# Graph-attention start-up, Q/K half staging and feed-forward weight loads: engine rebalancing, earlier mask work, direct SBUF-to-SBUF stacking

A Trainium2 kernel in Tile, reviewed for correctness before it was run.

## The reference

~~~python
import numpy as np
import jax
import jax.numpy as jnp
def _softmax(x, axis=-1):
    return jax.nn.softmax(x, axis=axis)
def _gelu(x):
    return jax.nn.gelu(x, approximate=True)
def _silu(x):
    return jax.nn.silu(x)
def _sigmoid(x):
    return jax.nn.sigmoid(x)
def _layernorm(x, axis=-1, eps=1e-5):
    m = jnp.mean(x, axis=axis, keepdims=True)
    v = jnp.var(x, axis=axis, keepdims=True)
    return (x - m) / jnp.sqrt(v + eps)
def _scatter_add(tgt, idx, src, axis=0):
    return tgt.at[idx].add(src)
def _segment_sum(src, seg, n):
    return jax.ops.segment_sum(src, seg, n)
kernel_name = 'mk_adj_seq_d2_adj_256_785318'
def setup_inputs(seed: int = 0):
    np.random.seed(seed)
    _w = jnp.asarray
    def _rec_inputs():
        import jax
        import jax.numpy as jnp
        _gk = jax.random.key(seed)
        x = -0.000929 + 1 * jax.random.normal(jax.random.fold_in(_gk, 1), (4096, 256), jnp.float32)
        _a = jax.random.bernoulli(jax.random.fold_in(_gk, 2), 0.00390625, (4096, 4096))
        _a = jnp.logical_or(_a, jnp.swapaxes(_a, -1, -2))
        _a = jnp.logical_or(_a, jnp.eye(4096, dtype=bool))
        adj = _a.astype(jnp.int32)
        return x, adj
    x, adj = _rec_inputs()
    def _L0_gnn_setup():
        import jax, jax.numpy as jnp
        import numpy as np
        NEG_INF = -9000000000000000.0
        LRELU_SLOPE = 0.2
        def _gat_layer(x, adj_mat, W, a):
            O = W.shape[-1]
            N = x.shape[0]
            Wh = jnp.einsum('nd,hdo->hno', x, W)
            src = jnp.einsum('hno,ho->hn', Wh, a[:, :O])
            dst = jnp.einsum('hno,ho->hn', Wh, a[:, O:])
            e = jax.nn.leaky_relu(src[:, :, None] + dst[:, None, :], LRELU_SLOPE)
            e = jnp.where(adj_mat[None, :, :] > 0, e, NEG_INF)
            alpha = jax.nn.softmax(e, axis=-1)
            out = jnp.einsum('hnm,hmo->hno', alpha, Wh)
            return jnp.transpose(out, (1, 0, 2)).reshape(N, -1)
        key = jax.random.key(seed)
        ks = jax.random.split(key, 6)
        N, D, H, O = (4096, 256, 8, 32)
        x = jax.random.normal(ks[0], (N, D), dtype=jnp.float32)
        adj_mat = jax.random.randint(ks[1], (N, N), 0, 2, dtype=jnp.int32)
        W1 = jax.random.normal(ks[2], (H, D, O), dtype=jnp.float32) * 0.1
        a1 = jax.random.normal(ks[3], (H, 2 * O), dtype=jnp.float32) * 0.1
        W2 = jax.random.normal(ks[4], (H, H * O, O), dtype=jnp.float32) * 0.1
        a2 = jax.random.normal(ks[5], (H, 2 * O), dtype=jnp.float32) * 0.1
        return {'x': x, 'adj_mat': adj_mat, 'W1': W1, 'a1': a1, 'W2': W2, 'a2': a2}
    _L0_gnn_all = _L0_gnn_setup()
    _L0_gnn_in = {k: v for k, v in _L0_gnn_all.items() if k in ('W1', 'a1', 'W2', 'a2', )}
    del _L0_gnn_all
    def _L1_gnn_setup():
        import jax, jax.numpy as jnp
        import numpy as np
        DIM = 256
        HEADS = 8
        DIM_FF = 1024
        N = 4096
        HEAD_DIM = DIM // HEADS
        SCALE = HEAD_DIM ** (-0.5)
        def layer_norm(x, gamma, beta, eps=1e-05):
            mu = jnp.mean(x, axis=-1, keepdims=True)
            var = jnp.var(x, axis=-1, keepdims=True)
            return (x - mu) * jax.lax.rsqrt(var + eps) * gamma + beta
        key = jax.random.key(seed)
        ks = jax.random.split(key, 8)
        x = jax.random.normal(ks[0], (N, DIM), dtype=jnp.float32)
        adj = jax.random.randint(ks[1], (N, N), 0, 2, dtype=jnp.int32)
        adj = adj.at[jnp.arange(N), jnp.arange(N)].set(1)
        s = 1.0 / np.sqrt(DIM)
        w_qkv = jax.random.normal(ks[2], (DIM, 3 * DIM), dtype=jnp.float32) * s
        w_proj = jax.random.normal(ks[3], (DIM, DIM), dtype=jnp.float32) * s
        b_proj = jnp.zeros((DIM,), jnp.float32)
        w1 = jax.random.normal(ks[4], (DIM, DIM_FF), dtype=jnp.float32) * s
        b1 = jnp.zeros((DIM_FF,), jnp.float32)
        w2 = jax.random.normal(ks[5], (DIM_FF, DIM), dtype=jnp.float32) / np.sqrt(DIM_FF)
        b2 = jnp.zeros((DIM,), jnp.float32)
        g1 = jnp.ones((DIM,), jnp.float32)
        be1 = jnp.zeros((DIM,), jnp.float32)
        g2 = jnp.ones((DIM,), jnp.float32)
        be2 = jnp.zeros((DIM,), jnp.float32)
        return {'x': x, 'adj': adj, 'w_qkv': w_qkv, 'w_proj': w_proj, 'b_proj': b_proj, 'w1': w1, 'b1': b1, 'w2': w2, 'b2': b2, 'g1': g1, 'be1': be1, 'g2': g2, 'be2': be2}
    _L1_gnn_all = _L1_gnn_setup()
    _L1_gnn_in = {k: v for k, v in _L1_gnn_all.items() if k in ('w_qkv', 'w_proj', 'b_proj', 'w1', 'b1', 'w2', 'b2', 'g1', 'be1', 'g2', 'be2', )}
    del _L1_gnn_all
    return {
        "x": x,
        "adj": adj,
        "L0_gnn_W1": _L0_gnn_in["W1"],
        "L0_gnn_a1": _L0_gnn_in["a1"],
        "L0_gnn_W2": _L0_gnn_in["W2"],
        "L0_gnn_a2": _L0_gnn_in["a2"],
        "L1_gnn_w_qkv": _L1_gnn_in["w_qkv"],
        "L1_gnn_w_proj": _L1_gnn_in["w_proj"],
        "L1_gnn_b_proj": _L1_gnn_in["b_proj"],
        "L1_gnn_w1": _L1_gnn_in["w1"],
        "L1_gnn_b1": _L1_gnn_in["b1"],
        "L1_gnn_w2": _L1_gnn_in["w2"],
        "L1_gnn_b2": _L1_gnn_in["b2"],
        "L1_gnn_g1": _L1_gnn_in["g1"],
        "L1_gnn_be1": _L1_gnn_in["be1"],
        "L1_gnn_g2": _L1_gnn_in["g2"],
        "L1_gnn_be2": _L1_gnn_in["be2"],
    }
def reference(x, adj, L0_gnn_W1, L0_gnn_a1, L0_gnn_W2, L0_gnn_a2, L1_gnn_w_qkv, L1_gnn_w_proj, L1_gnn_b_proj, L1_gnn_w1, L1_gnn_b1, L1_gnn_w2, L1_gnn_b2, L1_gnn_g1, L1_gnn_be1, L1_gnn_g2, L1_gnn_be2):
    import jax
    import jax.numpy as jnp
    def _L0_gnn_ref(x, adj_mat, W1, a1, W2, a2):
        import jax, jax.numpy as jnp
        import numpy as np
        NEG_INF = -9000000000000000.0
        LRELU_SLOPE = 0.2
        def _gat_layer(x, adj_mat, W, a):
            O = W.shape[-1]
            N = x.shape[0]
            Wh = jnp.einsum('nd,hdo->hno', x, W)
            src = jnp.einsum('hno,ho->hn', Wh, a[:, :O])
            dst = jnp.einsum('hno,ho->hn', Wh, a[:, O:])
            e = jax.nn.leaky_relu(src[:, :, None] + dst[:, None, :], LRELU_SLOPE)
            e = jnp.where(adj_mat[None, :, :] > 0, e, NEG_INF)
            alpha = jax.nn.softmax(e, axis=-1)
            out = jnp.einsum('hnm,hmo->hno', alpha, Wh)
            return jnp.transpose(out, (1, 0, 2)).reshape(N, -1)
        h = jax.nn.elu(_gat_layer(x, adj_mat, W1, a1)) + x
        out = jax.nn.elu(_gat_layer(h, adj_mat, W2, a2)) + h
        return out
    def _L1_gnn_ref(x, adj, w_qkv, w_proj, b_proj, w1, b1, w2, b2, g1, be1, g2, be2):
        import jax, jax.numpy as jnp
        import numpy as np
        DIM = 256
        HEADS = 8
        DIM_FF = 1024
        N = 4096
        HEAD_DIM = DIM // HEADS
        SCALE = HEAD_DIM ** (-0.5)
        def layer_norm(x, gamma, beta, eps=1e-05):
            mu = jnp.mean(x, axis=-1, keepdims=True)
            var = jnp.var(x, axis=-1, keepdims=True)
            return (x - mu) * jax.lax.rsqrt(var + eps) * gamma + beta
        n = x.shape[0]
        qkv = layer_norm(x, g1, be1) @ w_qkv
        qkv = qkv.reshape(n, 3, HEADS, HEAD_DIM)
        q, k, v = (qkv[:, 0], qkv[:, 1], qkv[:, 2])
        scores = jnp.einsum('nhd,mhd->hnm', q, k) * SCALE
        mask = (adj != 0)[None, :, :]
        scores = jnp.where(mask, scores, -jnp.inf)
        attn = jax.nn.softmax(scores, axis=-1)
        out = jnp.einsum('hnm,mhd->nhd', attn, v).reshape(n, DIM)
        x = x + out @ w_proj + b_proj
        h2 = layer_norm(x, g2, be2)
        ff = jax.nn.gelu(h2 @ w1 + b1) @ w2 + b2
        return x + ff
    x = _L0_gnn_ref(x, adj, L0_gnn_W1, L0_gnn_a1, L0_gnn_W2, L0_gnn_a2)
    x = _L1_gnn_ref(x, adj, L1_gnn_w_qkv, L1_gnn_w_proj, L1_gnn_b_proj, L1_gnn_w1, L1_gnn_b1, L1_gnn_w2, L1_gnn_b2, L1_gnn_g1, L1_gnn_be1, L1_gnn_g2, L1_gnn_be2)
    return x
~~~

## The kernel before

This version passed the check below.

Parts that the change does not touch are left out, as marked.

~~~python
from contextlib import ExitStack
import concourse.bass as bass
import concourse.tile as tile
from concourse import mybir
from concourse.masks import make_identity
from concourse._compat import with_exitstack
F32 = mybir.dt.float32
BF = mybir.dt.bfloat16
F16 = mybir.dt.float16
F8 = mybir.dt.float8e4
I32 = mybir.dt.int32
I8 = mybir.dt.int8
U8 = mybir.dt.uint8
U16 = mybir.dt.uint16
AF = mybir.ActivationFunctionType
ALU = mybir.AluOpType
AX = mybir.AxisListType
PSUM = bass.MemoryType.PSUM
DRAM = bass.MemoryType.DRAM
P = 128
BIG = 2.0**100
LRELU = 0.2
LN_EPS = 1e-5
# ... lines 24 to 45 left out
):
    nc = tc.nc
    N, D = x.shape
    H, _, O = gat_w1.shape
    F = w1.shape[1]
    NT = N // P
    DC = D // P
    FC = F // P
    NB = 512
    NNB = N // NB
    TB = NB // P
    MC = 8
    NMC = NT // MC
    HC = P // O
    VW = 3 * O
    SCALE = O**-0.5
    assert D == DC * P and H * O == D and O == 32 and H == 8
    const = ctx.enter_context(tc.tile_pool(name="const", bufs=1))
    feat = ctx.enter_context(tc.tile_pool(name="feat", bufs=1))
    dram = ctx.enter_context(tc.tile_pool(name="dram", bufs=1, space=DRAM))
    v_rows = dram.tile([N, N], BF, name="v_rows")
    v_cols = dram.tile([NNB, P, NT, NB], BF, name="v_cols")
    x_spill = dram.tile([NNB, P, DC, NB], F32, name="x_spill")
    feat_a = feat.tile([P, DC, N], F32, name="feat_a")
    feat_b = feat.tile([P, DC, N], F32, name="feat_b")
    ident = const.tile([P, P], BF, name="ident")
    make_identity(nc, ident)
    ident_f = const.tile([P, P], F32, name="ident_f")
    make_identity(nc, ident_f)
    KR = 2 * H + 1
    select = const.tile([P, H + 1, P], BF, name="select")
# ... lines 77 to 84 left out
    shift = const.tile([P, N], BF, name="shift")
    nc.gpsimd.memset(shift, 0.0)
    x_nat = feat_b.rearrange("p c n -> p (c n)").rearrange("p (t d) -> p t d", d=D)
    with tc.tile_pool(name="ps_x", bufs=4, space=PSUM) as ps_x:
        for q in range(NT // 4):
# ... lines 90 to 93 left out
            for c in range(DC):
                pt = ps_x.tile([P, NB], F32, name="pt")
# ... lines 96 to 105 left out
    def to_rows(dst, cols, k, ps_pool):
        for q in range(NT // 8):
            pr = ps_pool.tile([KR, 8, P], BF, name="pr", tag="turn")
# ... lines 109 to 111 left out
    def load_rows(pool, t, first):
        v = pool.tile([P, N], BF, name="v")
# ... lines 114 to 121 left out
    def load_cols(pool, nb, outside):
        chunks = []
        for k in range(NMC):
            b = pool.tile([P, MC, NB], BF, name="bias")
# ... lines 126 to 129 left out
    def row_peaks(peak, t, v, score, ps_pool, pool):
        part = pool.tile([P, H, NNB], F32, name="part")
        for w in range(NNB):
            cols = slice(w * NB, (w + 1) * NB)
            for hp in range(H // 2):
                ps = ps_pool.tile([P, 2, NB], F32, name="ps_peak")
# ... lines 136 to 141 left out
    def shift_rows(peak, tops, ps_pool, pool):
        cols = pool.tile([P, NT, KR], BF, name="shift_cols")
        neg = pool.tile([P, NT, H], F32, name="neg")
# ... lines 145 to 157 left out
    def new_values(pool, name):
        v_sb = pool.tile([P, NT, VW * H // 2], F32, name=name)
# ... lines 160 to 171 left out
    def gat_layer(src_t, dst_t, w, a, first):
        with ExitStack() as layer:
            prep = layer.enter_context(tc.tile_pool(name="prep", bufs=1))
            w_ext = prep.tile([P, DC, D + 2 * H], F32, name="w_ext")
# ... lines 176 to 180 left out
            a_sb = prep.tile([P, H, 2, O], F32, name="a_sb")
# ... lines 182 to 185 left out
            wa = prep.tile([P, H, O], F32, name="wa")
# ... lines 187 to 197 left out
            terms = prep.tile([P, NT, 2 * H], F32, name="terms")
            steep = prep.tile([P, NT, H], F32, name="steep")
            mean = prep.tile([P, DC], F32, name="mean")
            with ExitStack() as scope:
                rows = scope.enter_context(tc.tile_pool(name="rows", bufs=3))
                work = scope.enter_context(tc.tile_pool(name="peak_work", bufs=2))
                once = scope.enter_context(tc.tile_pool(name="peak_once", bufs=1))
                ps_t = scope.enter_context(tc.tile_pool(name="ps_t", bufs=2, space=PSUM))
                ps_p = scope.enter_context(tc.tile_pool(name="ps_p", bufs=3, space=PSUM))
                peak = once.tile([P, NT, H], F32, name="peak")
                for t in range(NT):
                    pw = ps_t.tile([P, 2 * H], F32, name="pw", tag="turn")
# ... lines 210 to 221 left out
                dst_cols = once.tile([P, NT, 2 * H], BF, name="dst_cols")
                dst_rows = once.tile([P, N], BF, name="dst_rows")
# ... lines 224 to 231 left out
                for t in range(NT):
                    v = load_rows(rows, t, first)
                    if first:
                        if t % 2 == 0:
                            stage = work.tile([P, NT, 2 * P], BF, name="stage")
                        for q in range(NT // 8):
                            pt = ps_t.tile([P, 8, P], BF, name="pv", tag="turn")
# ... lines 239 to 249 left out
                low = once.tile([P, NT, H], F32, name="low")
                top = once.tile([P, NT, H], F32, name="top")
# ... lines 252 to 256 left out
            vals = layer.enter_context(tc.tile_pool(name="vals", bufs=1))
            biases = layer.enter_context(tc.tile_pool(name="biases", bufs=5))
            work = layer.enter_context(tc.tile_pool(name="gat_work", bufs=2))
            tail = layer.enter_context(tc.tile_pool(name="gat_tail", bufs=1))
            ps_s = layer.enter_context(tc.tile_pool(name="ps_s", bufs=2, space=PSUM))
            ps_a = layer.enter_context(tc.tile_pool(name="ps_a", bufs=2, space=PSUM))
            ps_m = layer.enter_context(tc.tile_pool(name="ps_m", bufs=2, space=PSUM))
            v_sb = new_values(vals, "v_sb")
            for t in range(NT):
                pv = ps_m.tile([P, NB], F32, name="misc")
# ... lines 267 to 275 left out
            total = tail.tile([P, DC], F32, name="total")
            nc.vector.tensor_reduce(total, src_t, AX.X, ALU.add)
            for c in range(DC):
                pm = ps_m.tile([P, NB], F32, name="misc")
# ... lines 280 to 288 left out
            for nb in range(NNB):
                cols = slice(nb * NB, (nb + 1) * NB)
                chunks = load_cols(biases, nb, ALU.is_le)
                pe = ps_m.tile([P, NB], F32, name="misc")
                nc.tensor.matmul(pe, select[:, H, :], shift[:, cols], start=True, stop=True)
                empty = work.tile([P, NB], F32, name="empty")
                nc.scalar.copy(empty, pe)
                for c in range(DC):
                    num = tail.tile([P, NB], F32, name="num")
                    den = tail.tile([P, NB], F32, name="den")
                    for hp in range(c * HC // 2, (c + 1) * HC // 2):
                        slope = work.tile([P, 2, NB], F32, name="slope")
                        for j in range(2):
                            h = 2 * hp + j
                            pr = ps_m.tile([P, NB], F32, name="misc")
# ... lines 304 to 314 left out
                        av = ps_a.tile([P, NB], F32, name="av")
                        for mt in range(NT):
                            ps = ps_s.tile([P, 2, NB], F32, name="ps")
                            e = work.tile([P, 2, NB], F32, name="e", bufs=4)
# ... lines 319 to 367 left out
                    below = tail.tile([P, NB], F32, name="below")
# ... lines 369 to 384 left out
    wts = ctx.enter_context(tc.tile_pool(name="wts", bufs=1))
    vals = ctx.enter_context(tc.tile_pool(name="t_vals", bufs=1))
    ln = ctx.enter_context(tc.tile_pool(name="ln", bufs=1))
    def by_feature(src, n, name):
        t = wts.tile([P, n], F32, name=name)
# ... lines 390 to 398 left out
    b2_sb = wts.tile([1, D], F32, name="b2_sb")
    nc.sync.dma_start(b2_sb, b2.rearrange("(o d) -> o d", o=1))
    wp_sb = wts.tile([P, DC, D], F32, name="wp_sb")
    nc.sync.dma_start(wp_sb, w_proj.rearrange("(c p) e -> p c e", p=P))
    w1_sb = wts.tile([P, DC, F], F32, name="w1_sb")
    nc.sync.dma_start(w1_sb, w1.rearrange("(c p) f -> p c f", p=P))
    w2_sb = wts.tile([P, FC, D], F32, name="w2_sb")
    nc.sync.dma_start(w2_sb, w2.rearrange("(c p) e -> p c e", p=P))
    ones = wts.tile([1, P], F32, name="ones")
    nc.vector.memset(ones, 1.0)
    avg = wts.tile([P, P], F32, name="avg")
    nc.vector.memset(avg, 1.0 / D)
    eps = wts.tile([P, 1], F32, name="eps")
    nc.vector.memset(eps, LN_EPS)
    def layer_norm(xs, gamma, beta, ps_pool):
        pm = ps_pool.tile([P, NB], F32, name="misc")
        for c in range(DC):
            nc.tensor.matmul(pm, avg, xs[:, c, :], start=(c == 0), stop=(c == DC - 1))
        cen = ln.tile([P, DC, NB], F32, name="cen")
        res = ln.tile([P, DC, NB], F32, name="res")
# ... lines 419 to 421 left out
        pq = ps_pool.tile([P, NB], F32, name="misc")
        for c in range(DC):
            nc.tensor.matmul(pq, avg, res[:, c, :], start=(c == 0), stop=(c == DC - 1))
        dev = ln.tile([P, NB], F32, name="dev")
# ... lines 426 to 439 left out
    with tc.tile_pool(name="qkv_w", bufs=1) as qkv_w, tc.tile_pool(
        name="ps_q", bufs=4, space=PSUM
    ) as ps_q:
        wq_sb = qkv_w.tile([P, DC, 3 * D], F32, name="wq_sb")
        nc.sync.dma_start(wq_sb, w_qkv.rearrange("(c p) e -> p c e", p=P))
        for nb in range(NNB):
# ... lines 446 to 448 left out
            for s, to in ((0, q_t), (1, k_t)):
                for c in range(DC):
                    pq = ps_q.tile([P, NB], F32, name="misc")
# ... lines 452 to 463 left out
            for t in range(TB):
                pv = ps_q.tile([P, NB], F32, name="misc")
# ... lines 466 to 476 left out
    with ExitStack() as scope:
        rows = scope.enter_context(tc.tile_pool(name="t_rows", bufs=3))
        work = scope.enter_context(tc.tile_pool(name="t_peak_work", bufs=2))
        once = scope.enter_context(tc.tile_pool(name="t_peak_once", bufs=1))
        ps_p = scope.enter_context(tc.tile_pool(name="t_ps_p", bufs=3, space=PSUM))
        ps_t = scope.enter_context(tc.tile_pool(name="t_ps_t", bufs=2, space=PSUM))
        peak = once.tile([P, NT, H], F32, name="t_peak")
# ... lines 484 to 495 left out
        top = once.tile([P, NT, H], F32, name="t_top")
        nc.vector.tensor_scalar(top, peak, -0.5 * BIG, None, op0=ALU.max)
        shift_rows(peak, top, ps_t, once)
    biases = ctx.enter_context(tc.tile_pool(name="t_biases", bufs=4))
    work = ctx.enter_context(tc.tile_pool(name="t_work", bufs=2))
    tail = ctx.enter_context(tc.tile_pool(name="t_tail", bufs=1))
    ps_s = ctx.enter_context(tc.tile_pool(name="t_ps_s", bufs=2, space=PSUM))
    ps_a = ctx.enter_context(tc.tile_pool(name="t_ps_a", bufs=2, space=PSUM))
    ps_m = ctx.enter_context(tc.tile_pool(name="t_ps_m", bufs=2, space=PSUM))
    for nb in range(NNB):
        cols = slice(nb * NB, (nb + 1) * NB)
        chunks = load_cols(biases, nb, ALU.is_equal)
        att = ln.tile([P, DC, NB], F32, name="att", tag="cen")
        res = tail.tile([P, DC, NB], F32, name="xres")
        nc.sync.dma_start(res, x_spill[nb])
        for c in range(DC):
            den = ln.tile([P, NB], F32, name="t_den", tag="dev")
            for hp in range(c * HC // 2, (c + 1) * HC // 2):
                av = ps_a.tile([P, NB], F32, name="av")
                for mt in range(NT):
                    ps = ps_s.tile([P, 2, NB], F32, name="ps")
# ... lines 517 to 541 left out
                    e = work.tile([P, 2, NB], F32, name="e")
# ... lines 543 to 547 left out
        for c in range(DC):
            pp = ps_m.tile([P, NB], F32, name="misc")
# ... lines 550 to 561 left out
        HB = NB // 2
        for u in range(2):
            hid = tail.tile([P, FC, HB], F32, name="hid")
            for f in range(FC):
                ph = ps_m.tile([P, NB], F32, name="misc")
# ... lines 567 to 577 left out
            for t in range(HB // P):
                at = u * HB + t * P
                po = ps_m.tile([P, NB], F32, name="misc")
# ... lines 581 to 597 left out
                o_sb = work.tile([P, D], F32, name="o_sb")
                nc.vector.tensor_copy(o_sb, po[:, :D])
                nc.sync.dma_start(out[nb * NB + at : nb * NB + at + P, :], o_sb)
DST_MAX = 5.1
R_MAX = 1e13
VALUE_MAX = 12.0
GAT_DEN_MIN = 1e-5
UP = 32.0
class Checks:
    def __init__(self, nc, pool, n):
        self.nc = nc
        self.ok = pool.tile([P, n], F32, name="checks")
# ... lines 610 to 614 left out
    def below(self, pool, values, bound):
        top = pool.tile([P, 1], F32, name="check_top", tag="check_top")
# ... lines 617 to 621 left out
    def above(self, pool, values, bound):
        low = pool.tile([values.shape[0], 1], F32, name="check_low", tag="check_low")
# ... lines 624 to 629 left out
TILES = ((8, 8, 8, 8), (8, 8, 8, 8))
def block_starts(tiles):
    return [sum(tiles[:i]) for i in range(len(tiles))]
class Rows:
    def __init__(self, nc, blocks, tiles):
        self.nc, self.blocks, self.tiles = nc, blocks, tiles
    def load(self, to, at, cols=slice(None)):
        end = at + to.shape[1]
        for block, start, n in zip(self.blocks, block_starts(self.tiles), self.tiles):
# ... lines 639 to 655 left out
):
    nc = tc.nc
    N = adj.shape[0]
    H, D, O = weights[0][0].shape
    DC = D // P
    NT = N // P
    NL = len(weights)
    STARTS = [block_starts(tiles) for tiles in TILES]
    BT = max(max(tiles) for tiles in TILES)
    W = BT * P
    HB = 512
    NW = W // HB
    G = 4
    PER = HB // P
    NG = NT // G
    V1 = O + 1
    VW = 2 * V1
    BW = 6 * VW
    dram = ctx.enter_context(tc.tile_pool(name="g_dram", bufs=1, space=DRAM))
    s_d = [dram.tile([H, N], F32, name=f"s_d{l}") for l in range(NL)]
    keep = ctx.enter_context(tc.tile_pool(name="g_keep", bufs=1))
    some = ctx.enter_context(tc.tile_pool(name="g_some", bufs=2))
    mask_p = ctx.enter_context(tc.tile_pool(name="g_mask", bufs=10))
    stage_p = ctx.enter_context(tc.tile_pool(name="g_stage", bufs=2))
    rows_p = ctx.enter_context(tc.tile_pool(name="g_rows", bufs=2))
    t_p = ctx.enter_context(tc.tile_pool(name="g_t", bufs=3))
    s_p = ctx.enter_context(tc.tile_pool(name="g_s", bufs=2))
    ep = ctx.enter_context(tc.tile_pool(name="g_ep", bufs=1))
    ps = ctx.enter_context(tc.tile_pool(name="g_ps", bufs=1, space=PSUM))
    ident = keep.tile([P, P], BF, name="g_ident")
    make_identity(nc, ident)
    ident_f = keep.tile([P, P], F32, name="g_ident_f")
    make_identity(nc, ident_f)
    ident_h = keep.tile([P, P], F16, name="g_ident_h")
    nc.vector.tensor_copy(ident_h, ident)
    vst = [keep.tile([P, G, H, 2 * VW], F16, name=f"vst{q}") for q in range(NG)]
    def turn_bank(shape, dtype):
        return ps.tile(shape, dtype, name="turn", tag="turn", bufs=2)
    spare = []
    def spare_bank():
        spare.append(0)
        return ps.tile([P, 512], F32, name=f"bank{(len(spare) - 1) % 6}")
    tiny = keep.tile([P, 2], F16, name="g_tiny")
    nc.vector.memset(tiny, 2.0**-10)
    nc.vector.tensor_scalar(tiny, tiny, 2.0**-10, None, op0=ALU.mult)
    once = keep.tile([P, P], F8, name="g_once")
    nc.scalar.activation(once, ident, AF.Identity, saturate=False)
# ... lines 703 to 705 left out
    bits = rows_p.tile([P, P], F16, name="g_rows")
    seen = keep.tile([P, 3], F32, name="g_seen")
# ... lines 708 to 719 left out
    def mask_load(nb, c, i):
        r = rows_p.tile([P, 2, G * P], I32, name="g_adj", bufs=3)
# ... lines 722 to 727 left out
    def mask_clip(nb, c, i):
        v = rows_p.tile([P, G * P, 2], F8, name="adj_8", bufs=6)
# ... lines 730 to 740 left out
    def mask_turn(nb, c, i):
        if i == 0:
            pool, name = (mask_p, "mask") if nb == 0 else (stage_p, "stage")
            built[nb, c] = pool.tile([P, NW, G, HB], F8, name=name)
# ... lines 745 to 757 left out
    def mask_fetch(l, nb, c):
        b = mask_p.tile([P, NW, G, HB], F8, name="mask")
# ... lines 760 to 769 left out
    def weights_of(l):
        w, a = weights[l]
        L = Layer()
        L.w_ext = keep.tile([P, DC, D + 2 * H], F32, name="g_w_ext")
# ... lines 774 to 778 left out
        a_sb = ep.tile([P, H, 2, O], F32, name="ev_narrow")
# ... lines 780 to 782 left out
        wa = ep.tile([P, DC, H, O], F32, name="e_x")
# ... lines 784 to 795 left out
        L.terms = keep.tile([P, 2, NT, H], F32, name=f"g_terms{l}")
        L.negd = L.terms[:, 1]
        L.r = keep.tile([P, NT, H], F32, name=f"g_r{l}")
        L.tops = keep.tile([P, NT], F32, name=f"g_tops{l}")
        L.ft = {}
        layers.append(L)
    def rows_ahead(l, q):
        if q < NG:
            coming_rows[l, q] = rows_p.tile([P, G, D], F32, name="g_rows")
            rows[l].load(coming_rows[l, q], G * q)
    def preparation(l, q, bank):
        L = layers[l]
        held = {}
        def features(c):
            if c == 0:
                L.ft[q] = stage_p.tile([P, DC, HB], F32, name="g_ft", tag="stage")
            pt = bank()
            for t in range(G):
                nc.tensor.transpose(
                    pt[:, t * P : (t + 1) * P], coming_rows[l, q][:, t, c * P : (c + 1) * P], ident_f
                )
            nc.scalar.copy(L.ft[q][:, c, :], pt)
            if c == DC - 1:
                del coming_rows[l, q]
                if l == 0 or q + 1 != NG - 2:
                    rows_ahead(l, q + 1)
        def values(t):
            at = G * q + t
            pv = bank()
            for c in range(DC):
                nc.tensor.matmul(
                    pv[:, : D + 2 * H],
                    L.ft[q][:, c, t * P : (t + 1) * P],
                    L.w_ext[:, c, :],
# ... lines 830 to 832 left out
            nc.vector.tensor_copy(
                L.terms[:, :, at, :], pv[:, D : D + 2 * H].rearrange("p (k h) -> p k h", k=2)
            )
            big = some.tile([P, 2, H], F32, name="g_big")
            for i, scale in enumerate((-1.0, -LRELU)):
                nc.scalar.activation(big[:, i, :], L.negd[:, at, :], AF.Exp, scale=scale)
            nc.scalar.activation(L.r[:, at, :], L.terms[:, 0, at, :], AF.Exp, scale=LRELU - 1.0)
            nc.vector.tensor_reduce(
                L.tops[:, at : at + 1], pv[:, :D], AX.X, ALU.max, apply_absolute_value=True
            )
            prod = held[t] = some.tile([P, H, 2, V1], F32, name="g_prod")
            by_head = big.rearrange("p i h -> p h i").unsqueeze(3)
            nc.vector.tensor_tensor(
                prod[:, :, :, :O],
                pv[:, :D].rearrange("p (h o) -> p h o", o=O).unsqueeze(2).to_broadcast([P, H, 2, O]),
                by_head.to_broadcast([P, H, 2, O]),
                op=ALU.mult,
            )
            nc.vector.tensor_scalar(prod[:, :, :, O:], by_head, UP, None, op0=ALU.mult)
        def split(t):
            part = held.pop(t).rearrange("p h i v -> p h (i v)")
            halves = vst[q][:, t].rearrange("p h (k v) -> p h k v", k=2)
            nc.scalar.copy(halves[:, :, 0, :], part)
            nc.gpsimd.tensor_tensor(halves[:, :, 1, :], part, halves[:, :, 0, :], op=ALU.subtract)
        def term_rows():
            pr = bank()[: G * H, :P]
            nc.tensor.transpose(
                pr, L.terms[:, 0, G * q : G * (q + 1)].rearrange("p t h -> p (t h)"), ident_f
            )
            sr = some.tile([G * H, P], F32, name="g_sr")
            nc.scalar.copy(sr, pr)
            for t in range(G):
                at = (G * q + t) * P
                nc.sync.dma_start(s_d[l][:, at : at + P], sr[t * H : (t + 1) * H])
        steps = [lambda c=c: features(c) for c in range(DC)]
        for t in range(G):
            steps.append(lambda t=t: values(t))
            if t > 0:
                steps.append(lambda t=t: split(t - 1))
        return steps + [term_rows, lambda: split(G - 1)]
    def check_values(l):
        L = layers[l]
# ... lines 875 to 884 left out
    def s_fetch(l, nb, p):
        s_b = s_p.tile([P, 2, W], F32, name="s_b")
# ... lines 887 to 891 left out
    def compare(i):
        l, nb, p, g = groups[i]
        L, s_b = layers[l], s_of[l, nb, p]
        t8 = s8[i] = t_p.tile([P, 2, NW, G, HB], F8, name="t8")
# ... lines 896 to 912 left out
    def pair_end(l, nb, p, ev):
        L = layers[l]
# ... lines 915 to 923 left out
        def block(name, last):
            return ep.tile([P, BT, 2, last], F32, name=name)[:, :n]
# ... lines 926 to 945 left out
        def step_divide():
            y = held["y"]
            checks.above(ep, y[:, :, :, O].rearrange("p t j -> p (t j)"), GAT_DEN_MIN)
            inv = ep.tile([P, BT, 2], F32, name="e_inv")[:, :n]
# ... lines 950 to 1002 left out
    def fetches(i):
        l, nb, p, g = groups[i]
        if g == 2:
            nxt = (l, nb, p + 1) if p + 1 < H // 2 else (l, nb + 1, 0)
            if nxt[1] < len(TILES[l]):
                s_of[nxt] = s_fetch(*nxt)
        if g == 5 and l + 1 < NL and nb + 1 == len(TILES[l]) and p + 1 == H // 2:
            s_of[l + 1, 0, 0] = s_fetch(l + 1, 0, 0)
        if p + 1 == H // 2 and following(l, nb):
            for c in ((0, 1), (), (2,), (3,), (4,), (5,), (6,), (7,))[g]:
                mask_fetch(*following(l, nb), c)
    def begin():
        rows_ahead(0, 0)
        weights_of(0)
        load_ahead(3)
        units = own[: 2 * 2 * NW]
        for q in range(2):
            for k, step in enumerate(preparation(0, q, spare_bank)):
                step()
                if q == 1 and k in (2, 4, 6, 8):
                    mask_clip(*units[k // 2 - 1])
        s_of[0, 0, 0] = s_fetch(0, 0, 0)
        for k, u in enumerate(units):
            mask_turn(*u)
            if k + 4 < len(units):
                mask_clip(*units[k + 4])
            else:
                mask_clip(*turns[0][k + 4 - len(units)])
        for i in range(2):
            for step in compare(i):
                step()
    ev = acc = None
    ordered = {mybir.EngineType.PE, mybir.EngineType.Activation, mybir.EngineType.DVE}
    ctx.enter_context(tc.manual_schedule(engines=ordered))
    begin()
    for i, (l, nb, p, g) in enumerate(groups):
        if l + 1 < NL and nb == 1 and p == 0 and g == NG - 1:
            weights_of(l + 1)
        fetches(i)
        side = []
        def beside(steps, since, until):
            for k, step in enumerate(steps):
                side.append((since + (until - since) * (k + 0.5) / len(steps), step))
        made = prepared.get(i)
        if i + 1 in prepared and prepared[i + 1][0] > 0:
            if prepared[i + 1][1] in (0, NG - 2):
                rows_ahead(*prepared[i + 1])
# ... lines 1050 to 1065 left out
        if g == 0:
            banks = -(-2 * tiles // 3)
            acc = [ps.tile([P, 512], F32, name=f"bank{k}") for k in range(banks)]
# ... lines 1069 to 1077 left out
        if g == NG - 1:
            ev = (
                ep.tile([P, 2 * BT, 2 * VW], F32, name="ev_broad"),
                ep.tile([P, BT, VW], F32, name="ev_narrow"),
# ... lines 1082 to 1126 left out
DEN_MIN = 1e-20
DEN_MAX = 1e20
# ... lines 1129 to 1147 left out
):
    nc = tc.nc
    N, D = out.shape
    DC = D // P
    F = w1.shape[1]
    FC = F // P
    NT = N // P
    NB = 512
    NNB = N // NB
    TB = NB // P
    MC = 8
    HC = 4
    O = P // HC
    SCALE = O**-0.5
    QI = HC * NB // P
    NQ = NNB * DC
    dram = ctx.enter_context(tc.tile_pool(name="u_dram", bufs=1, space=DRAM))
    half_d = dram.tile([2, 2, DC, P, N], F16, name="half_d")
    den_d = dram.tile([NQ, HC, NB], F32, name="den_d")
    inv_d = dram.tile([NQ, HC, NB], F32, name="inv_d")
    att_d = dram.tile([DC, P, N], F32, name="att_d")
    wts = ctx.enter_context(tc.tile_pool(name="u_wts", bufs=1))
    def by_feature(src, n, name):
        t = wts.tile([P, n], F32, name=name)
        with nc.allow_non_contiguous_dma(reason="one small vector"):
            nc.sync.dma_start(t, src.rearrange("(c p) -> p c", p=P))
        return t
    g1_sb = by_feature(g1, DC, "u_g1")
    be1_sb = by_feature(be1, DC, "u_be1")
    g2_sb = by_feature(g2, DC, "u_g2")
    be2_sb = by_feature(be2, DC, "u_be2")
    b1_sb = by_feature(b1, FC, "u_b1")
    ones = wts.tile([P, O], F32, name="u_ones")
    nc.vector.memset(ones, 1.0)
    eps = wts.tile([P, 1], F32, name="u_eps")
    nc.vector.memset(eps, LN_EPS)
    ident_f = wts.tile([P, P], F32, name="u_ident")
    make_identity(nc, ident_f)
    dens = wts.tile([P, NQ, QI], F32, name="u_dens")
    def normed(xs, ln):
        mean = ln.tile([P, TB], F32, name="ln_mean")
        nc.vector.tensor_reduce(mean, xs, AX.X, ALU.add)
        nc.vector.tensor_scalar(mean, mean, -1.0 / D, None, op0=ALU.mult)
        square = ln.tile([P, D], F32, name="ln_square")
        dev = ln.tile([P, TB], F32, name="ln_dev")
# ... lines 1193 to 1199 left out
        res = ln.tile([P, TB, D], F32, name="ln_rows")
# ... lines 1201 to 1210 left out
    def turned(res, gamma, beta, ln, ps_pool):
        hn = ln.tile([P, DC, NB], F32, name="ln_cols")
        for c in range(DC):
            pt = ps_pool.tile([P, NB], F32, name="misc")
            for t in range(TB):
                nc.tensor.transpose(
                    pt[:, t * P : (t + 1) * P], res[:, t, c * P : (c + 1) * P], ident_f
                )
            nc.scalar.activation(
# ... lines 1220 to 1222 left out
                bias=beta[:, c : c + 1],
                scale=gamma[:, c : c + 1],
            )
        return hn
    with ExitStack() as scope:
        vals = scope.enter_context(tc.tile_pool(name="u_vals", bufs=1))
        k_st = vals.tile([P, DC * HC, N], F16, name="u_k")
        v_sb = vals.tile([P, NT, D], F32, name="u_v")
        blocks = scope.enter_context(tc.tile_pool(name="u_blocks", bufs=2))
        masks = scope.enter_context(tc.tile_pool(name="u_masks", bufs=5))
        block_tiles = {}
        def stack(to, i, order, cols):
            for a, kind in enumerate(order):
                first = half_d[i, kind, 0, 0:1, cols]
                nc.sync.dma_start(
                    to[a * O : (a + 1) * O],
                    spread(first, [[N, O], [O * N, DC * HC], [1, NB]]),
                )
        def load_queries(nb):
            q_st = blocks.tile([P, DC * HC, NB], F16, name="u_q")
            stack(q_st, 0, (0, 1, 0, 1), slice(nb * NB, (nb + 1) * NB))
            block_tiles[nb] = q_st, []
        def load_chunk(nb, k):
            b = masks.tile([P, MC, NB], U8, name="u_mask")
# ... lines 1247 to 1251 left out
        with ExitStack() as qkv:
            qkv_w = qkv.enter_context(tc.tile_pool(name="u_qkv_w", bufs=1))
            some = qkv.enter_context(tc.tile_pool(name="u_qkv", bufs=2))
            ln = qkv.enter_context(tc.tile_pool(name="u_ln", bufs=2))
            lnc = qkv.enter_context(tc.tile_pool(name="u_lnc", bufs=2))
            hv = qkv.enter_context(tc.tile_pool(name="u_hv", bufs=3))
            ps_q = qkv.enter_context(tc.tile_pool(name="u_ps_q", bufs=8, space=PSUM))
            wq_sb = qkv_w.tile([P, DC, 3 * D], F32, name="u_wq")
            nc.sync.dma_start(wq_sb, w_qkv.rearrange("(c p) e -> p c e", p=P))
            def ready(nb):
                xs = some.tile([P, TB, D], F32, name="u_x")
# ... lines 1263 to 1266 left out
            for nb in range(NNB):
                cols = slice(nb * NB, (nb + 1) * NB)
                hn = across
                if nb + 2 < NNB:
                    standing[nb + 2] = ready(nb + 2)
                if nb + 1 < NNB:
                    across = turned(standing.pop(nb + 1), g1_sb, be1_sb, lnc, ps_q)
                for i in (1, 0):
                    halves = hv.tile([P, 2, DC, NB], F16, name="u_halves")
                    for c in range(DC):
                        pq = ps_q.tile([P, NB], F32, name="misc")
                        for k in range(DC):
# ... lines 1279 to 1284 left out
                            )
                        nc.scalar.copy(halves[:, 0, c, :], pq)
                        nc.vector.tensor_tensor(
                            halves[:, 1, c, :], pq, halves[:, 0, c, :], op=ALU.subtract
                        )
                    for kind in range(2):
                        nc.sync.dma_start(
                            half_d[i, kind, :, :, cols].rearrange("c p n -> p c n"),
                            halves[:, kind],
                        )
                for t in range(TB):
                    pv = ps_q.tile([P, NB], F32, name="misc")
                    for k in range(DC):
                        nc.tensor.matmul(
                            pv[:, :D],
                            hn[:, k, t * P : (t + 1) * P],
                            wq_sb[:, k, 2 * D : 3 * D],
                            start=(k == 0),
                            stop=(k == DC - 1),
                        )
                    nc.scalar.copy(v_sb[:, nb * TB + t, :], pv[:, :D])
                for b in (nb - 1,) if nb + 1 < NNB else (nb - 1, nb):
                    if b >= 0:
                        at = slice(b * NB, (b + 1) * NB)
                        stack(k_st[:, :, at], 1, (0, 0, 1, 1), at)
                    if b == 0:
                        load_queries(0)
                if 2 <= nb < 2 + NT // MC:
                    load_chunk(0, nb - 2)
        work = scope.enter_context(tc.tile_pool(name="u_work", bufs=10))
        tail = scope.enter_context(tc.tile_pool(name="u_tail", bufs=1))
        ps_s = scope.enter_context(tc.tile_pool(name="u_ps_s", bufs=3, space=PSUM))
        ps_a = scope.enter_context(tc.tile_pool(name="u_ps_a", bufs=1, space=PSUM))
        sums_of = {}
        later = []
        def weights(nb, c, mt, u):
            q_st, chunks = block_tiles[nb]
            mask = chunks[mt // MC][:, mt % MC, :].unsqueeze(1).to_broadcast([P, 2, NB])
            ps = ps_s.tile([P, 2, NB], F32, name="u_ps")
            for j in range(2):
                h = c * HC + 2 * u + j
                nc.tensor.matmul(
                    ps[:, j, :],
                    k_st[:, h, mt * P : (mt + 1) * P],
                    q_st[:, h, :],
                    start=True,
# ... lines 1331 to 1333 left out
            e = work.tile([P, 2, NB], F32, name="u_e")
            nc.vector.scalar_tensor_tensor(e, mask, 0.0, ps, op0=ALU.not_equal, op1=ALU.mult)
            return e
        def four(to, lefts, es, start, stop):
            for j in range(HC):
                nc.tensor.matmul(
# ... lines 1340 to 1345 left out
        def weigh(nb, c, mt, es):
            if mt == 0:
                sums_of["av"] = ps_a.tile([P, NB], F32, name="u_av")
# ... lines 1349 to 1351 left out
            if mt == NT - 1:
                num = tail.tile([P, NB], F32, name="u_num", bufs=2)
                nc.scalar.copy(num, sums_of["av"])
                sums_of[nb, c] = num
        def total(nb, c, mt, both):
            if mt == 1:
                sums_of["dn"] = ps_a.tile([P, NB], F32, name="u_dn")
# ... lines 1359 to 1361 left out
        def quad_end(nb, c):
            at = nb * DC + c
            cols = slice(nb * NB, (nb + 1) * NB)
            den = tail.tile([P, NB], F32, name="u_den")
# ... lines 1366 to 1370 left out
            def step_invert():
                inv = tail.tile([P, QI], F32, name="u_inv")
                nc.vector.reciprocal(inv, dens[:, at, :])
                nc.sync.dma_start(spread(inv_d[at], [[QI, P], [1, QI]]), inv)
            def step_spread():
                wide = tail.tile([P, NB], F32, name="u_wide")
# ... lines 1377 to 1392 left out
        for i in range(len(units) + 5):
# ... lines 1394 to 1402 left out
            if i < len(units):
                es_of[i].append(weights(*units[i], 1))
                if i % 2 == 1:
                    both_of[i] = []
                    for u in range(HC // 2):
                        both = work.tile([P, 2, NB], F32, name="u_both", bufs=6)
                        nc.gpsimd.tensor_tensor(both, es_of[i - 1][u], es_of[i][u], op=ALU.add)
                        both_of[i].append(both)
            if i >= 5 and i % 2 == 1:
                total(*units[i - 4], both_of.pop(i - 4))
            if i % 2 == 0 and later:
                later.pop(0)()
        while later:
            later.pop(0)()
    with ExitStack() as scope:
        big = scope.enter_context(tc.tile_pool(name="u_big", bufs=1))
        ln = scope.enter_context(tc.tile_pool(name="u_ln2", bufs=2))
        tail = scope.enter_context(tc.tile_pool(name="u_ff", bufs=2))
        ps_m = scope.enter_context(tc.tile_pool(name="u_ps_m", bufs=8, space=PSUM))
        wp_sb = big.tile([P, DC, D], F32, name="u_wp")
        nc.sync.dma_start(wp_sb, w_proj.rearrange("(c p) e -> p c e", p=P))
        def by_row(src, name):
            t = big.tile([P, D], F32, name=name)
            nc.sync.dma_start(t, spread(src, [[0, P], [1, D]]))
            return t.unsqueeze(1).to_broadcast([P, TB, D])
        bp_sb = by_row(b_proj, "u_bp")
        b2_sb = by_row(b2, "u_b2")
        w1_sb = big.tile([P, DC, F], F32, name="u_w1")
        nc.sync.dma_start(w1_sb, w1.rearrange("(c p) f -> p c f", p=P))
        w2_sb = big.tile([P, FC, D], F32, name="u_w2")
        nc.sync.dma_start(w2_sb, w2.rearrange("(c p) e -> p c e", p=P))
        inside = big.tile(list(dens.shape), F32, name="u_inside")
# ... lines 1435 to 1437 left out
        def projected(nb):
            res = tail.tile([P, TB, D], F32, name="u_xres")
            rows.load(res, nb * TB)
            att = tail.tile([P, DC, NB], F32, name="u_att")
            nc.sync.dma_start(
                att, att_d[:, :, nb * NB : (nb + 1) * NB].rearrange("c p n -> p c n")
            )
            nc.gpsimd.tensor_tensor(res, res, bp_sb, op=ALU.add)
            for t in range(TB):
                pp = ps_m.tile([P, NB], F32, name="misc")
                for k in range(DC):
                    nc.tensor.matmul(
                        pp[:, :D],
                        att[:, k, t * P : (t + 1) * P],
                        wp_sb[:, k, :],
                        start=(k == 0),
                        stop=(k == DC - 1),
                    )
                nc.vector.tensor_tensor(res[:, t, :], res[:, t, :], pp[:, :D], op=ALU.add)
            res_n = normed(res, ln)
            nc.gpsimd.tensor_tensor(res, res, b2_sb, op=ALU.add)
            return res, res_n
        res, res_n = projected(0)
        hn = turned(res_n, g2_sb, be2_sb, ln, ps_m)
        for nb in range(NNB):
            more = nb + 1 < NNB
            if more:
                res_next, res_n = projected(nb + 1)
            hid = tail.tile([P, FC, NB], F32, name="u_hid")
            for f in range(FC):
                ph = ps_m.tile([P, NB], F32, name="misc")
                for k in range(DC):
                    nc.tensor.matmul(
                        ph,
                        w1_sb[:, k, f * P : (f + 1) * P],
                        hn[:, k, :],
                        start=(k == 0),
# ... lines 1475 to 1479 left out
            if more:
                hn = turned(res_n, g2_sb, be2_sb, ln, ps_m)
            for t in range(TB):
                at = t * P
                po = ps_m.tile([P, NB], F32, name="misc")
# ... lines 1485 to 1509 left out
):
    nc = tc.nc
    N, D = x.shape
    flags = ctx.enter_context(tc.tile_pool(name="flags", bufs=1))
    count = flags.tile([1, 1], I32, name="unsafe")
    with ExitStack() as scope:
        dram = scope.enter_context(tc.tile_pool(name="layers_d", bufs=1, space=DRAM))
        rows = [Rows(nc, [x], [N // P])]
        for l, tiles in enumerate(TILES):
            blocks = [
                dram.tile([n * P, D], F32, name=f"rows{l}_{i}") for i, n in enumerate(tiles)
            ]
            rows.append(Rows(nc, blocks, tiles))
        mask_d = [
            dram.tile([N // 512, P, 4 * 512], U8, name=f"mask{i}") for i in range(N // 512)
        ]
        some = scope.enter_context(tc.tile_pool(name="checks_p", bufs=1))
# ... lines 1527 to 1529 left out
        held = some.tile([P, 1], F32, name="held")
        nc.vector.tensor_reduce(held, checks.ok, AX.X, ALU.min)
        ones = some.tile([P, 1], F32, name="held_ones")
        nc.vector.memset(ones, 1.0)
        with tc.tile_pool(name="ps_held", bufs=1, space=PSUM) as ps_h:
            pc = ps_h.tile([1, 1], F32, name="held_sum")
# ... lines 1536 to 1540 left out
_INS = [
# ... lines 1542 to 1545 left out
_OUTS = [((4096, 256), "float32")]
def kernel(**inputs):
# ... lines 1548 to 1554 left out
    for name in _INS:
        a = _np.ascontiguousarray(inputs[name])
        arrays[f"in_{name}_dram"] = a
        args.append(
            nc.dram_tensor(
# ... lines 1560 to 1562 left out
    for i, (shape, dtype) in enumerate(_OUTS):
        dt = _mybir.dt.from_np(_np.dtype(dtype))
        args.append(nc.dram_tensor(f"out_{i}_dram", shape, dt, kind="ExternalOutput").ap())
# ... lines 1566 to 1571 left out
~~~

## The change

The change shortens the start-up of the attention phases. In the GAT part it moves the small term copy to ScalarE, lets the exponentials read PSUM directly, moves the fp16 split copy to VectorE, and starts clipping and turning masks during the first two preparation steps. In the transformer part the key halves, and the queries of block 0, go from `halves` straight into `k_st` and `u_q` by SBUF-to-SBUF DMA. Only later query blocks still pass through a smaller `half_d`. The last phase loads its first rows and projection weight ahead of the large feed-forward weights.

~~~diff
--- before.py
+++ after.py
@@ -675,12 +675,12 @@
     s_d = [dram.tile([H, N], F32, name=f"s_d{l}") for l in range(NL)]
     keep = ctx.enter_context(tc.tile_pool(name="g_keep", bufs=1))
     some = ctx.enter_context(tc.tile_pool(name="g_some", bufs=2))
     mask_p = ctx.enter_context(tc.tile_pool(name="g_mask", bufs=10))
+    s_p = ctx.enter_context(tc.tile_pool(name="g_s", bufs=2))
     stage_p = ctx.enter_context(tc.tile_pool(name="g_stage", bufs=2))
     rows_p = ctx.enter_context(tc.tile_pool(name="g_rows", bufs=2))
     t_p = ctx.enter_context(tc.tile_pool(name="g_t", bufs=3))
-    s_p = ctx.enter_context(tc.tile_pool(name="g_s", bufs=2))
     ep = ctx.enter_context(tc.tile_pool(name="g_ep", bufs=1))
     ps = ctx.enter_context(tc.tile_pool(name="g_ps", bufs=1, space=PSUM))
     ident = keep.tile([P, P], BF, name="g_ident")
     make_identity(nc, ident)
@@ -829,15 +829,15 @@
                     L.w_ext[:, c, :],
                     start=(c == 0),
                     stop=(c == DC - 1),
                 )
-            nc.vector.tensor_copy(
+            nc.scalar.copy(
                 L.terms[:, :, at, :], pv[:, D : D + 2 * H].rearrange("p (k h) -> p k h", k=2)
             )
-            big = some.tile([P, 2, H], F32, name="g_big")
+            big = some.tile([P, 2, H], F32, name="g_big", bufs=4)
             for i, scale in enumerate((-1.0, -LRELU)):
-                nc.scalar.activation(big[:, i, :], L.negd[:, at, :], AF.Exp, scale=scale)
-            nc.scalar.activation(L.r[:, at, :], L.terms[:, 0, at, :], AF.Exp, scale=LRELU - 1.0)
+                nc.scalar.activation(big[:, i, :], pv[:, D + H : D + 2 * H], AF.Exp, scale=scale)
+            nc.scalar.activation(L.r[:, at, :], pv[:, D : D + H], AF.Exp, scale=LRELU - 1.0)
             nc.vector.tensor_reduce(
                 L.tops[:, at : at + 1], pv[:, :D], AX.X, ALU.max, apply_absolute_value=True
             )
             prod = held[t] = some.tile([P, H, 2, V1], F32, name="g_prod")
@@ -851,9 +851,9 @@
             nc.vector.tensor_scalar(prod[:, :, :, O:], by_head, UP, None, op0=ALU.mult)
         def split(t):
             part = held.pop(t).rearrange("p h i v -> p h (i v)")
             halves = vst[q][:, t].rearrange("p h (k v) -> p h k v", k=2)
-            nc.scalar.copy(halves[:, :, 0, :], part)
+            nc.vector.tensor_copy(halves[:, :, 0, :], part)
             nc.gpsimd.tensor_tensor(halves[:, :, 1, :], part, halves[:, :, 0, :], op=ALU.subtract)
         def term_rows():
             pr = bank()[: G * H, :P]
             nc.tensor.transpose(
@@ -1018,17 +1018,19 @@
         units = own[: 2 * 2 * NW]
         for q in range(2):
             for k, step in enumerate(preparation(0, q, spare_bank)):
                 step()
+                if q == 0 and k in (3, 5, 7, 9):
+                    mask_clip(*units[(k - 3) // 2])
                 if q == 1 and k in (2, 4, 6, 8):
-                    mask_clip(*units[k // 2 - 1])
+                    if k > 2:
+                        mask_turn(*units[k // 2 - 2])
+                    mask_clip(*units[k // 2 + 3])
         s_of[0, 0, 0] = s_fetch(0, 0, 0)
-        for k, u in enumerate(units):
-            mask_turn(*u)
-            if k + 4 < len(units):
-                mask_clip(*units[k + 4])
-            else:
-                mask_clip(*turns[0][k + 4 - len(units)])
+        for k in range(3, len(units)):
+            mask_turn(*units[k])
+            if k - 3 < len(turns[0]):
+                mask_clip(*turns[0][k - 3])
         for i in range(2):
             for step in compare(i):
                 step()
     ev = acc = None
@@ -1161,9 +1163,9 @@
     SCALE = O**-0.5
     QI = HC * NB // P
     NQ = NNB * DC
     dram = ctx.enter_context(tc.tile_pool(name="u_dram", bufs=1, space=DRAM))
-    half_d = dram.tile([2, 2, DC, P, N], F16, name="half_d")
+    half_d = dram.tile([2, DC, P, N], F16, name="half_d")
     den_d = dram.tile([NQ, HC, NB], F32, name="den_d")
     inv_d = dram.tile([NQ, HC, NB], F32, name="inv_d")
     att_d = dram.tile([DC, P, N], F32, name="att_d")
     wts = ctx.enter_context(tc.tile_pool(name="u_wts", bufs=1))
@@ -1230,18 +1232,26 @@
         v_sb = vals.tile([P, NT, D], F32, name="u_v")
         blocks = scope.enter_context(tc.tile_pool(name="u_blocks", bufs=2))
         masks = scope.enter_context(tc.tile_pool(name="u_masks", bufs=5))
         block_tiles = {}
-        def stack(to, i, order, cols):
+        def stack(to, order, cols):
             for a, kind in enumerate(order):
-                first = half_d[i, kind, 0, 0:1, cols]
+                first = half_d[kind, 0, 0:1, cols]
                 nc.sync.dma_start(
                     to[a * O : (a + 1) * O],
                     spread(first, [[N, O], [O * N, DC * HC], [1, NB]]),
                 )
-        def load_queries(nb):
+        def stacked(to, halves, order):
+            for a, kind in enumerate(order):
+                by_chunk = to[a * O : (a + 1) * O].rearrange("p (c j) n -> p c j n", c=DC)
+                for j in range(HC):
+                    nc.sync.dma_start(by_chunk[:, :, j, :], halves[j * O : (j + 1) * O, kind])
+        def load_queries(nb, halves=None):
             q_st = blocks.tile([P, DC * HC, NB], F16, name="u_q")
-            stack(q_st, 0, (0, 1, 0, 1), slice(nb * NB, (nb + 1) * NB))
+            if halves is None:
+                stack(q_st, (0, 1, 0, 1), slice(nb * NB, (nb + 1) * NB))
+            else:
+                stacked(q_st, halves, (0, 1, 0, 1))
             block_tiles[nb] = q_st, []
         def load_chunk(nb, k):
             b = masks.tile([P, MC, NB], U8, name="u_mask")
             nc.sync.dma_start(
@@ -1286,13 +1296,18 @@
                         nc.scalar.copy(halves[:, 0, c, :], pq)
                         nc.vector.tensor_tensor(
                             halves[:, 1, c, :], pq, halves[:, 0, c, :], op=ALU.subtract
                         )
-                    for kind in range(2):
-                        nc.sync.dma_start(
-                            half_d[i, kind, :, :, cols].rearrange("c p n -> p c n"),
-                            halves[:, kind],
-                        )
+                    if i == 1:
+                        stacked(k_st[:, :, cols], halves, (0, 0, 1, 1))
+                    elif nb == 0:
+                        load_queries(0, halves)
+                    else:
+                        for kind in range(2):
+                            nc.sync.dma_start(
+                                half_d[kind, :, :, cols].rearrange("c p n -> p c n"),
+                                halves[:, kind],
+                            )
                 for t in range(TB):
                     pv = ps_q.tile([P, NB], F32, name="misc")
                     for k in range(DC):
                         nc.tensor.matmul(
@@ -1302,14 +1317,8 @@
                             start=(k == 0),
                             stop=(k == DC - 1),
                         )
                     nc.scalar.copy(v_sb[:, nb * TB + t, :], pv[:, :D])
-                for b in (nb - 1,) if nb + 1 < NNB else (nb - 1, nb):
-                    if b >= 0:
-                        at = slice(b * NB, (b + 1) * NB)
-                        stack(k_st[:, :, at], 1, (0, 0, 1, 1), at)
-                    if b == 0:
-                        load_queries(0)
                 if 2 <= nb < 2 + NT // MC:
                     load_chunk(0, nb - 2)
         work = scope.enter_context(tc.tile_pool(name="u_work", bufs=10))
         tail = scope.enter_context(tc.tile_pool(name="u_tail", bufs=1))
@@ -1425,24 +1434,23 @@
             t = big.tile([P, D], F32, name=name)
             nc.sync.dma_start(t, spread(src, [[0, P], [1, D]]))
             return t.unsqueeze(1).to_broadcast([P, TB, D])
         bp_sb = by_row(b_proj, "u_bp")
-        b2_sb = by_row(b2, "u_b2")
-        w1_sb = big.tile([P, DC, F], F32, name="u_w1")
-        nc.sync.dma_start(w1_sb, w1.rearrange("(c p) f -> p c f", p=P))
-        w2_sb = big.tile([P, FC, D], F32, name="u_w2")
-        nc.sync.dma_start(w2_sb, w2.rearrange("(c p) e -> p c e", p=P))
+        wp_sb = big.tile([P, DC, D], F32, name="u_wp")
+        nc.sync.dma_start(wp_sb, w_proj.rearrange("(c p) e -> p c e", p=P))
         inside = big.tile(list(dens.shape), F32, name="u_inside")
         nc.vector.tensor_scalar(inside, dens, DEN_MIN, DEN_MAX, op0=ALU.max, op1=ALU.min)
         nc.vector.tensor_tensor(inside, inside, dens, op=ALU.is_equal)
         nc.vector.tensor_reduce(checks.column(), inside, AX.XY, ALU.min)
-        def projected(nb):
+        def rows_of(nb):
             res = tail.tile([P, TB, D], F32, name="u_xres")
             rows.load(res, nb * TB)
             att = tail.tile([P, DC, NB], F32, name="u_att")
             nc.sync.dma_start(
                 att, att_d[:, :, nb * NB : (nb + 1) * NB].rearrange("c p n -> p c n")
             )
+            return res, att
+        def projected(res, att):
             nc.gpsimd.tensor_tensor(res, res, bp_sb, op=ALU.add)
             for t in range(TB):
                 pp = ps_m.tile([P, NB], F32, name="misc")
                 for k in range(DC):
@@ -1456,14 +1464,20 @@
                 nc.vector.tensor_tensor(res[:, t, :], res[:, t, :], pp[:, :D], op=ALU.add)
             res_n = normed(res, ln)
             nc.gpsimd.tensor_tensor(res, res, b2_sb, op=ALU.add)
             return res, res_n
-        res, res_n = projected(0)
+        first = rows_of(0)
+        b2_sb = by_row(b2, "u_b2")
+        w1_sb = big.tile([P, DC, F], F32, name="u_w1")
+        nc.sync.dma_start(w1_sb, w1.rearrange("(c p) f -> p c f", p=P))
+        w2_sb = big.tile([P, FC, D], F32, name="u_w2")
+        nc.sync.dma_start(w2_sb, w2.rearrange("(c p) e -> p c e", p=P))
+        res, res_n = projected(*first)
         hn = turned(res_n, g2_sb, be2_sb, ln, ps_m)
         for nb in range(NNB):
             more = nb + 1 < NNB
             if more:
-                res_next, res_n = projected(nb + 1)
+                res_next, res_n = projected(*rows_of(nb + 1))
             hid = tail.tile([P, FC, NB], F32, name="u_hid")
             for f in range(FC):
                 ph = ps_m.tile([P, NB], F32, name="misc")
                 for k in range(DC):
~~~

## The check

The check is the build for the chip, then a run in the instruction-level simulator with its race detector on. The run must end, and the outputs must be finite and agree with the reference within bounds. The ways it can end:

A. it passes
B. a data race: two accesses to the same memory (SBUF, PSUM or DRAM) that nothing orders, a PSUM bank conflict among them
C. a semaphore race: a wait that different increments can meet, or an increment or clear that is not ordered with a wait and can change what the wait sees
D. deadlock or hang: instructions wait on each other for ever, whether the build finds the cycle, the simulator stops, or the run times out
E. NaN or inf turns up in an output or on the way
F. wrong values: finite, but they differ from the reference by more than the check allows
G. a read of memory that was never written or still holds another tile's data, or an access out of bounds
H. the build refuses the kernel: no space, an operand or instruction that the hardware rules do not allow, or a check of the builder such as low-precision accumulation
I. the chip stops the program with an error

## The review, before the run

**Mask pipeline in `begin`.** This has the most counting.
- `preparation` yields 2 + 4 + 3 + 2 = 11 steps, so k = 3, 5, 7, 9 and k = 2, 4, 6, 8 all exist.
- At q = 0, units 0 to 3 are clipped. At q = 1, k = 2 clips unit 4. Then k = 4, 6, 8 turn units 0, 1, 2 and clip units 5, 6, 7.
- The final loop turns units 3 to 7 and clips `turns[0][0..]`.
- Every unit is clipped once, turned once, and in the old order. At most 5 `adj_8` tiles are live against `bufs=6`.
- `len(turns[0])` should be 4, one chunk of 2·NW units. The guard `if k - 3 < len(turns[0])` then skips only k = 7 and leaves the main loop the same state as before. A longer list would leave one extra clip, but the old indexing and the new guard both point to 4.
- Turns use the `turn` banks and preparation uses `bank0..5`. These are separate tags, so no new slot cycle appears on the ordered engines.

**`values` and PSUM.**
- `terms[:, 0]` was `pv[:, D:D+H]` and `negd` was `pv[:, D+H:D+2H]`, so the new operands hold identical fp32 values.
- ScalarE now reads `pv` four times and VectorE reads the same bank in `tensor_reduce` and `tensor_tensor`. The Trainium skill's page "PSUM — Partial Sum Buffer" says read against read in one bank and quadrant also collides. The tile framework orders same-bank pairs within a tensor, in program order, so this is neither a collision nor a cycle.
- `big` is written by ScalarE and read by VectorE, with a tracked dependency.

**`split`.** VectorE writes the fp16 high half, then GpSimd subtracts from SBUF. `g_prod` has two slots, and split(t−1) precedes values(t+1) in the code, so it cannot block itself.

**SBUF space.** `g_big` grows by 2 × 64 = 128 bytes per partition. The main pools come to about 199 KB, plus `ep` at roughly 13 KB, against about 213 KB usable. Reused tags such as `name="ev_narrow"` for `a_sb` show that space is tight. Hidden tiles prevent an exact sum. Moving `g_s` changes addresses, not the total.

**`stacked`.**
- Source `halves[j*O:(j+1)*O, kind]` is [32, DC, 512]. Destination `by_chunk[:, :, j, :]` is [32, DC, 512].
- Feature c·128 + j·32 + o lands in head c·4 + j, partition a·32 + o, the layout that `stack` produced.
- All of a, j and c are covered, so each `cols` range of `k_st` is fully written: 16 DMAs per block over 8 blocks.
- Partition is dim 0 on both sides, both dtypes are F16 without a cast, and runs are 1 KiB.
- Orders (0,0,1,1) and (0,1,0,1) are kept, so the four half products are unchanged.
- `u_halves` has three slots, each released after its DMAs.

**`half_d`.** It loses its leading axis in both writer and reader. The `spread` steps N and O·N still match [DC, P, N]. Block 0 is never written there, but its queries come from `halves`. The old `load_queries(0)` at `b == 0` is removed. Visible code reads blocks 1 to 7 only if the hidden unit loop asks for the next block, as it must already have done.

**`u_wp` allocated twice.** The earlier `wp_sb = big.tile(...)` and its DMA lie outside the hunk and remain. The added pair takes the same tag in a `bufs=1` pool. The first tile has one accessor, its own DMA, so it is released when that lands. The second DMA waits for that release, and the projections read the second tile. This is redundant traffic, not a cycle or a stale read.

**Feed-forward order.** `b2_sb`, `w1_sb` and `w2_sb` are assigned before `projected(*first)` and the loop use them. `u_xres` and `u_att` keep two slots and the same rotation.

**Numerics.** Exp inputs, the fp16 split and matmul operands are the same values, so no tolerance moves.

Least trust: the SBUF budget of the GAT pools with `g_big` at `bufs=4`, then the repeated `u_wp`.

A 81%, B 4%, C 1%, D 4%, E 1%, F 2%, G 2%, H 5%, I 0%.

Forecast: A.

## The result

The version passed the check. It also gave the right result on a Trainium2 chip.

## Which parts matter

Each of these was run through the same check:

- the change without its part at lines 679 to 682 (from `stage_p = ctx.enter_context(tc.tile_pool(name="g_stage", bufs=2))`) of the kernel before: passed the check
- the change without its part at lines 1241 to 1311 (from `def load_queries(nb):`) of the kernel before: was refused by the build ("IndexError: too many indices for AP: access pattern is 4-dimensional, but 5 were indexed /   line 1574, in kernel: kernel_body(tc, *args) /   line 1536, in kernel_body: unshifted_transformer(tc, rows[2], mask_d, *rest, checks)")

## Why

The passing run shows a build without refusal, no race, and outputs within bounds. The lines below explain why each risky place holds. The slips named are not run unless a run is cited.

**Mask slots in `begin`.** Take one `adj_8` tile per clip, in six slots.
- Trip q = 0 clips units 0 to 3, and q = 1 at k = 2 clips unit 4, so five tiles are live before the first turn.
- Turns of units 0, 1 and 2 then precede the clips of 5, 6 and 7. The tail loop turns unit k before it clips `turns[0][k - 3]`.
- The seventh clip (unit 6, at k = 6) reuses the slot of unit 0, turned at k = 4. The ninth clip reuses the slot of unit 2, turned at k = 8. Each holder's last use stands earlier in the code than the write that waits for it.
- With four slots, the clip of unit 4 would need the slot of unit 0, whose turn stands later. That could be a cycle on the in-order engines.
- The definition of `turns[0]` is left out. A length of four is inferred from two chunks filling `own[: 2 * 2 * NW]`.

**`values`.** The old `terms[:, 0]` and `negd` were copies of `pv[:, D : D + H]` and `pv[:, D + H : D + 2 * H]`. The exponentials now read those columns directly, so the fp32 inputs are the same. Swapping the two slices would feed each exponential the wrong term. ScalarE and VectorE both read this bank, and the framework serialises same-bank accesses of two engines within a tensor.

**`split`.** VectorE writes the half that GpSimd subtracts, a tracked dependency in SBUF. `g_prod` has two slots, and `split(t - 1)` stands before `values(t + 1)` in `steps`.

**Direct stacking.** The old path put feature c·128 + j·32 + o in head c·4 + j, partition a·32 + o. `"p (c j) n -> p c j n"` with source `halves[j * O : (j + 1) * O, kind]` gives the same place. Exchanging c and j would mix heads. Keys keep (0, 0, 1, 1) and queries (0, 1, 0, 1), so the 128-row contraction still sums all four half products.

**`half_d`.** Block 0 is no longer written there. In the visible code it is read only if `load_queries(0)` is called without `halves`, and `elif nb == 0: load_queries(0, halves)` covers that block. A leftover old call would read unwritten DRAM. The run without lines 1241 to 1311 stopped in the build on "too many indices for AP: access pattern is 4-dimensional, but 5 were indexed". The reverted part begins after `stack`, so `stack` kept its four indices there, and the one visible five-index use left in that run is the old write `half_d[i, kind, :, :, cols]`. That run shows that the smaller tile and its new callers must go together. It does not test the stacking by itself.

**Last phase.** `u_wp` is allocated and loaded twice in a `bufs=1` pool. The first tile has only its own DMA as accessor, and that stands before the second load, which waits for its release. `projected` reads the rebound name, so it gets the second tile. `b2_sb` is assigned before `projected(*first)`.

**Pool order.** The change without lines 679 to 682 also passes, so moving `g_s` is not needed to pass it.

Not settled: the exact SBUF margin, and which other single parts could be left out.

## On a chip

The version also gave the right result on a Trainium2 chip, so the simulator pass is not the only evidence. The skill's PSUM page says that overlapping accesses by two engines to one bank and quadrant raise an error and can return wrong data; `pv` is read by ScalarE and VectorE, and the chip result speaks only for the run that was made.

## The review in hindsight

The forecast was right. What decided it was closing each moved access by counting. It followed clips and turns through both preparation trips to "At most 5 `adj_8` tiles are live against `bufs=6`". It also wrote out feature c·128 + j·32 + o on both sides of `stacked`.

The doubled `u_wp` was seen and judged correctly: "redundant traffic, not a cycle or a stale read".

Two parts are thinner. The figure "about 199 KB" is given without its terms, so a reader cannot check the place it trusts least; the build settled that.

It also did not ask which pool the earlier `mask_turn` calls draw on. They now run between preparation steps, where `g_ft` uses the tag `stage`. The line `pool, name = (mask_p, "mask") if nb == 0 else (stage_p, "stage")` keeps first-block masks out of those two slots.

## What to carry to other kernels

When pipeline steps are moved earlier, number each tile's first write and last use in code order, and check that every slot's previous holder finishes earlier in the code than the next write. When a DRAM round trip becomes a direct copy, write the index map of both paths with partition, head and chunk, and look for readers of the part no longer written. When a scratch tile loses an axis, change every access in the same edit: here the run with the old callers was refused by the build.
